# A change to a kernel

A Trainium2 kernel in Tile for eight cores. Each change is traced through the code before it is run; then its result is given, and at the end why.

## The inputs

From the reference program:

~~~python
kernel_name = 'mk_seq_postln_d1_jaxref_r8_26aad3'
_drawn_inputs = setup_float32
def setup_float32(seed: int=0):
    np.random.seed(seed)
    _w = jnp.asarray
    def _L0_attn_setup():
        import jax, jax.numpy as jnp
        import numpy as np
        import math
        NUM_HEADS = 8
        D_HEAD = 128
        DEPTH = 1
        LAMBDA_INIT = 0.8 - 0.6 * math.exp(-0.3 * DEPTH)
        EPS = 1e-05
        key = jax.random.key(0)
        ks = jax.random.split(key, 10)
        B, N, D = (2, 256, 128)
        s = 0.02
        return {'X': jax.random.normal(ks[0], (B, N, D), jnp.float32), 'Wq': jax.random.normal(ks[1], (2 * D_HEAD * NUM_HEADS, D), jnp.float32) * s, 'Wk': jax.random.normal(ks[2], (2 * D_HEAD * NUM_HEADS, D), jnp.float32) * s, 'Wv': jax.random.normal(ks[3], (2 * D_HEAD * NUM_HEADS, D), jnp.float32) * s, 'Wo': jax.random.normal(ks[4], (D, 2 * D_HEAD * NUM_HEADS), jnp.float32) * s, 'lambda_q1': jax.random.normal(ks[5], (NUM_HEADS, D_HEAD), jnp.float32) * 0.1, 'lambda_k1': jax.random.normal(ks[6], (NUM_HEADS, D_HEAD), jnp.float32) * 0.1, 'lambda_q2': jax.random.normal(ks[7], (NUM_HEADS, D_HEAD), jnp.float32) * 0.1, 'lambda_k2': jax.random.normal(ks[8], (NUM_HEADS, D_HEAD), jnp.float32) * 0.1, 'rms_scale': jnp.ones((2 * D_HEAD,), jnp.float32)}
    _L0_attn_in = _L0_attn_setup()
    def _L0_ffn_setup():
        import jax, jax.numpy as jnp
        import numpy as np
        NUM_EXPERTS = 8
        EXPERT_CAPACITY = 2.0
        key = jax.random.key(0)
        k1, k2, k3, k4 = jax.random.split(key, 4)
        B, T, C, H, E = (4, 512, 128, 512, NUM_EXPERTS)
        x = jax.random.normal(k1, (B, T, C), jnp.float32)
        gate_w = jax.random.normal(k2, (C, E), jnp.float32) * 0.02
        w1 = jax.random.normal(k3, (E, C, H), jnp.float32) * 0.02
        w2 = jax.random.normal(k4, (E, H, C), jnp.float32) * 0.02
        return {'x': x, 'gate_w': gate_w, 'w1': w1, 'w2': w2}
    _L0_ffn_in = _L0_ffn_setup()
    _d = {'L0_attn_X': _L0_attn_in['X'], 'L0_attn_Wq': _L0_attn_in['Wq'], 'L0_attn_Wk': _L0_attn_in['Wk'], 'L0_attn_Wv': _L0_attn_in['Wv'], 'L0_attn_Wo': _L0_attn_in['Wo'], 'L0_attn_lambda_q1': _L0_attn_in['lambda_q1'], 'L0_attn_lambda_k1': _L0_attn_in['lambda_k1'], 'L0_attn_lambda_q2': _L0_attn_in['lambda_q2'], 'L0_attn_lambda_k2': _L0_attn_in['lambda_k2'], 'L0_attn_rms_scale': _L0_attn_in['rms_scale'], 'L0_ffn_gate_w': _L0_ffn_in['gate_w'], 'L0_ffn_w1': _L0_ffn_in['w1'], 'L0_ffn_w2': _L0_ffn_in['w2']}
    _x0 = _d['L0_attn_X']
    _d['L0_attn_X'] = jax.random.normal(jax.random.fold_in(jax.random.key(0), 1), (2, 1024, 128), dtype=_x0.dtype)
    del _x0
    return _d
def setup_float32(seed=0):
    import zlib
    import numpy as np
    out = dict(_drawn_inputs(seed))
    spreads = {'L0_attn_rms_scale': (1.0, 0.2)}
    factors = {'L0_attn_lambda_k2': 3.025, 'L0_ffn_gate_w': 5.373, 'L0_ffn_w1': 4.805, 'L0_ffn_w2': 4.739}
    for name, (base, spread) in spreads.items():
        noise = np.random.default_rng([zlib.crc32(name.encode()), seed]).standard_normal(out[name].shape)
        drawn = base * np.exp(spread * noise) if base else spread * noise
        out[name] = jnp.asarray(drawn.astype(out[name].dtype))
    for name, factor in factors.items():
        out[name] = (out[name] * factor).astype(out[name].dtype)
    return out
def setup_inputs():
    return {k: jnp.asarray(v).astype(jnp.bfloat16) for k, v in setup_float32(0).items()}
~~~

## The kernel

This version passes the check below.

~~~python
import math
import concourse.bass as bass
from concourse import mybir
from concourse.libnrt import PhysicalAddress, get_dma_mask_from_physical, logical_to_physical_core_id
from concourse.masks import make_identity
F32 = mybir.dt.float32
F16 = mybir.dt.float16
BF = mybir.dt.bfloat16
ALU = mybir.AluOpType
ACTF = mybir.ActivationFunctionType
ENG = mybir.EngineType
LAMBDA_INIT = 0.8 - 0.6 * math.exp(-0.3)
SCALE = 1.0 / math.sqrt(128.0)
EPS = 1e-5
GROUP = [list(range(8))]
ROUNDS = 4
CAND = 32
S_MIN = 1.0
S_MAX = 32768.0
def input_shard_spec():
    return {"L0_attn_X": ("core_a", None, None)}
def kernel(tc, ins, outs):
    nc = tc.nc
    with tc.manual_schedule(engines={ENG.PE, ENG.Activation, ENG.DVE, ENG.Pool, ENG.SP}):
        kernel_body(tc, nc, ins, outs)
def kernel_body(tc, nc, ins, outs):
    X = ins["L0_attn_X"]
    out = outs[0]
    with tc.sbuf_pool(name="cst", bufs=1) as cst, tc.sbuf_pool(
        name="work", bufs=3
    ) as work, tc.psum_pool(name="pM", bufs=1) as pM:
        wqo = cst.tile([128, 2, 128], BF, name="wqo")
        wko = cst.tile([128, 2, 128], BF, name="wko")
        wvo = cst.tile([128, 2, 128], BF, name="wvo")
        woo = cst.tile([128, 128, 2], BF, name="woo")
        wq0 = cst.tile([128, 2, 128], BF, name="wq0")
        wk0 = cst.tile([128, 2, 128], BF, name="wk0")
        xk = cst.tile([128, 8, 128], BF, name="xk")
        w1 = cst.tile([128, 8, 512], BF, name="w1")
        w2 = cst.tile([128, 8, 4, 128], BF, name="w2")
        gw = cst.tile([128, 8], BF, name="gw")
        gs = cst.tile([128, 2], BF, name="gs")
        lam4 = cst.tile([8, 4, 128], BF, name="lam4")
        Wq, Wk, Wv, Wo = (ins["L0_attn_W" + c] for c in "qkvo")
        pairs = "(p j) d -> p j d"
        z = cst.tile([128, 2, 128], F32, name="z")
        warm = cst.tile([128, 512], BF, name="warm")
        idb = cst.tile([128, 128], BF, name="idb")
        nc.scalar.dma_start(out=xk[:], in_=X[0].rearrange("(p t) d -> p t d", t=8))
        pid_sp = nc.sync.partition_id()
        hrow = bass.ds(pid_sp * 256, 256)
        nc.scalar.dma_start(out=wq0[:], in_=Wq[0:256, :].rearrange(pairs, j=2))
        nc.scalar.dma_start(out=wk0[:], in_=Wk[0:256, :].rearrange(pairs, j=2))
        nc.vector.memset(warm[:], 0.0)
        make_identity(nc, idb[:])
        nc.scalar.preload_act_table_set("natural_log_exp_and_others")
        nc.sync.dma_start(out=wqo[:], in_=Wq[hrow, :].rearrange(pairs, j=2))
        nc.sync.dma_start(out=wko[:], in_=Wk[hrow, :].rearrange(pairs, j=2))
        nc.sync.dma_start(out=gw[:], in_=ins["L0_ffn_gate_w"][:, :])
        nc.sync.dma_start(out=gs[:], in_=ins["L0_attn_rms_scale"].rearrange("(p j) -> p j", j=2))
        nc.sync.dma_start(out=woo[:], in_=Wo[:, hrow].rearrange("d (p j) -> d p j", j=2))
        nc.sync.dma_start(out=wvo[:], in_=Wv[hrow, :].rearrange(pairs, j=2))
        for i, n in enumerate(("lambda_q1", "lambda_k1", "lambda_q2", "lambda_k2")):
            nc.sync.dma_start(out=lam4[:, i], in_=ins["L0_attn_" + n][:, :])
        idf = cst.tile([128, 128], F32, name="idf")
        idh = cst.tile([128, 128], F16, name="idh")
        idc = cst.tile([128, 136], F16, name="idc")
        onesf = cst.tile([128, 128], F32, name="onesf")
        onesb = cst.tile([128, 128], BF, name="onesb")
        onesh = cst.tile([128, 128], F16, name="onesh")
        mhalf = cst.tile([128, 2], F32, name="mhalf")
        epst = cst.tile([128, 1], F32, name="epst")
        xk1 = cst.tile([128, 8, 130], BF, name="xk1")
        nc.vector.memset(onesb[:], 1.0)
        nc.vector.memset(onesf[:], 1.0)
        nc.vector.memset(onesh[:], 1.0)
        nc.vector.memset(mhalf[:], -0.5)
        nc.vector.memset(epst[:], EPS)
        nc.vector.memset(xk1[:, :, 128:130], 1.0)
        ci = cst.tile([128, CAND], mybir.dt.int32, name="ci")
        cand = cst.tile([128, ROUNDS, CAND], F32, name="cand")
        step = cst.tile([128, ROUNDS, CAND], F32, name="step")
        candl = cst.tile([128, CAND + 1], F32, name="candl")
        stepl = [cst.tile([128, CAND + 1], F32, name="stepl%d" % b) for b in range(2)]
        nc.vector.tensor_copy(idf[:], idb[:])
        nc.vector.tensor_copy(idh[:, 0:128], idb[:])
        nc.vector.tensor_scalar(idc[:, 0:128], idb[:], -1.0 / 128, None, op0=ALU.add)
        nc.gpsimd.tensor_copy(xk1[:, 0:4, 0:128], xk[:, 0:4])
        nc.gpsimd.tensor_copy(xk1[:, 4:8, 0:128], xk[:, 4:8])
        allo = cst.tile([128, 2, 2, 4, 128], BF, name="allo")
        xoT = cst.tile([128, 256], BF, name="xoT")
        xT = cst.tile([128, 8, 128], BF, name="xT")
        M0 = cst.tile([128, 256], F16, name="M0")
        ownM = cst.tile([128, 256], F16, name="ownM")
        ownG = cst.tile([128, 264], F16, name="ownG")
        allM = cst.tile([128, 8, 256], F16, name="allM")
        allG = cst.tile([128, 8, 264], F16, name="allG")
        QT = cst.tile([128, 8, 512], F16, name="QT")
        nlam = cst.tile([128, 8], F32, name="nlam")
        acc = cst.tile([128, 2, 136], F32, name="acc")
        gsf = cst.tile([128, 2], F32, name="gsf")
        gwc = cst.tile([128, 8], F32, name="gwc")
        gwl = cst.tile([128, 8], F16, name="gwl")
        woT = cst.tile([128, 2, 136], F16, name="woT")
        rall = cst.tile([128, 8, 2, 2], F32, name="rall")
        okc = cst.tile([128, 1], F32, name="okc")
        flag = cst.tile([1, 1], mybir.dt.int32, name="flag")
        pid = nc.vector.partition_id()
        pid_pool = nc.gpsimd.partition_id()
        own_x = xk[:].rearrange("p (j c) d -> p j c d", j=2)[:, :, bass.ds(pid % 4, 1)].rearrange("p j o d -> p j (o d)")
        x1 = cst.tile([128, 2, 128], F32, name="x1")
        x1b = cst.tile([128, 2, 128], BF, name="x1b")
        x1lo = cst.tile([128, 2, 128], BF, name="x1lo")
        x1T = cst.tile([128, 256], BF, name="x1T")
        p = cst.tile([128, 2, 8], F32, name="p")
        pall = cst.tile([128, 8, 16], F32, name="pall")
        tall = cst.tile([128, 8, 2], F32, name="tall")
        wm = cst.tile([128, 2, 8], F32, name="wm")
        st = cst.tile([128, 2, 6], F32, name="st")
        mv = cst.tile([128, 2, 2], F32, name="mv")
        rstd = cst.tile([128, 2], F32, name="rstd")
        fin = cst.tile([128, 2, 128], BF, name="fin")
        def rstd_of(j):
            nc.scalar.activation(rstd[:, j : j + 1], mv[:, j, 1:2], ACTF.Ln, bias=epst[:])
            nc.scalar.activation(rstd[:, j : j + 1], rstd[:, j : j + 1], ACTF.Exp, scale=-0.5)
        mxn = cst.tile([128, 2], F32, name="mxn")
        gd = cst.tile([128, 2, 8], F32, name="gd")
        se = cst.tile([128, 2], F32, name="se")
        pe = cst.tile([128, 2, 8], F32, name="pe")
        def gate_max(j):
            nc.vector.tensor_reduce(mxn[:, j : j + 1], acc[:, j, 128:136], axis=mybir.AxisListType.X, op=ALU.max)
        def gate_sub(j):
            nc.vector.tensor_scalar(gd[:, j], acc[:, j, 128:136], mxn[:, j : j + 1], None, op0=ALU.subtract)
        def gate_exp(j):
            nc.scalar.activation(
                pe[:, j], gd[:, j], ACTF.Exp, scale=rstd[:, j : j + 1], accum_out=se[:, j : j + 1]
            )
        def x1b_of(j):
            nc.vector.tensor_scalar(x1b[:, j], acc[:, j, 0:128], rstd[:, j : j + 1], None, op0=ALU.mult)
        def x1T_of(j, t):
            nc.tensor.transpose(t[:], x1b[:, j], idb[:])
            nc.vector.tensor_copy(x1T[:, j * 128 : j * 128 + 128], t[:])
        def gate_p(j):
            nc.vector.reciprocal(se[:, j : j + 1], se[:, j : j + 1])
            nc.vector.tensor_scalar(p[:, j], pe[:, j], se[:, j : j + 1], None, op0=ALU.mult)
        ve = cst.tile([128, 1], F32, name="ve")
        vj = cst.tile([128, 128], F32, name="vj")
        gt = cst.tile([128, 8], F32, name="gt")
        gq = cst.tile([128, 8], F32, name="gq")
        def gate_half(j):
            nc.vector.tensor_scalar(
                gd[:, j], acc[:, j, 128:136], mxn[:, j : j + 1], 0.5, op0=ALU.subtract, op1=ALU.mult
            )
        def rstd_pool(j):
            nc.vector.tensor_tensor_reduce(
                out=vj[:], in0=acc[:, j, 0:128], in1=acc[:, j, 0:128], scale=1.0 / 128, scalar=EPS,
                op0=ALU.mult, op1=ALU.add, accum_out=ve[:],
            )
            nc.gpsimd.tensor_tensor(rstd[:, j : j + 1], ve[:], mhalf[:, 0:1], op=ALU.pow)
        def gate_tanh(j):
            nc.scalar.activation(gt[:], gd[:, j], ACTF.Tanh, scale=rstd[:, j : j + 1])
            nc.vector.tensor_scalar(gq[:], gt[:], -1.0, 1.0, op0=ALU.mult, op1=ALU.add)
            nc.vector.reciprocal(gq[:], gq[:])
            nc.vector.scalar_tensor_tensor(
                out=pe[:, j], in0=gt[:], scalar=1.0, in1=gq[:], op0=ALU.add, op1=ALU.mult, accum_out=se[:, j : j + 1]
            )
        EARLY = 8
        SOON = (1, 2, 3, 4, 0, 5)
        hps = {}
        hts = {}
        def f1_mm(e, j, half=None):
            if (e, j) not in hps:
                pool, tag = (pM, "mB") if (e, j) == (0, 0) else (py, "Y") if j == 0 and 4 <= e < 7 else (ph, "h")
                hps[e, j] = pool.tile([128, 4, 128], F32, tag=tag, name="h")
            for k in range(4) if half is None else (2 * half, 2 * half + 1):
                nc.tensor.matmul(
                    hps[e, j][:, k], lhsT=w1[:, e, bass.ds(k, 128, 4)], rhs=x1T[:, j * 128 : j * 128 + 128],
                    start=True, stop=True,
                )
        def f1_gelu(e, j):
            hts[e, j] = work.tile([128, 4, 128], BF, tag="hT", bufs=16, name="hT")
            nc.scalar.activation(hts[e, j][:], hps[e, j][:], ACTF.Gelu)
        def norm(rs, lam, us, js, P):
            t1 = {}
            for j in js:
                nc.vector.reciprocal(rs[:, j], us[j][:, :, 128])
            for j in js:
                t1[j] = work.tile([128, 128], F32, tag="t1%d" % j, name="t1")
                nc.vector.tensor_scalar(
                    t1[j][:], us[j][:, 1, 0:128], rs[:, j, 1:2], lam, op0=ALU.mult, op1=ALU.mult
                )
            for j in js:
                nc.vector.scalar_tensor_tensor(
                    out=P[:, j], in0=us[j][:, 0, 0:128], scalar=rs[:, j, 0:1], in1=t1[j][:],
                    op0=ALU.mult, op1=ALU.add,
                )
        def fmisc(shape, dt):
            v = hps[2, 0][:].rearrange("p k n -> p (k n)").bitcast(dt)
            if len(shape) == 2:
                return v[:, 0 : shape[1]]
            return v[:, 0 : shape[1] * shape[2]].rearrange("p (a b) -> p a b", a=shape[1])
        def safe_attention(x1p):
            with tc.sbuf_pool(name="fb", bufs=1) as fb:
                nc.scalar.preload_act_table_set("natural_log_exp_and_others")
                xTf = fb.tile([128, 8, 128], F32, name="xTf")
                xoTf = fb.tile([128, 256], F32, name="xoTf")
                nc.vector.tensor_copy(xTf[:], xT[:])
                nc.vector.tensor_copy(xoTf[:], xoT[:])
                t = fmisc([128, 2, 128], F32)
                for j in range(2):
                    nc.tensor.matmul(
                        t[:, j], lhsT=xoT[:, j * 128 : j * 128 + 128], rhs=idc[:, 0:128], start=True, stop=True
                    )
                nc.vector.tensor_copy(acc[:, :, 0:128], t)
                t = fmisc([128, 2, 8], F32)
                for j in range(2):
                    nc.tensor.matmul(
                        t[:, j], lhsT=xoTf[:, j * 128 : j * 128 + 128], rhs=gwc[:], start=True, stop=True
                    )
                nc.vector.tensor_copy(acc[:, :, 128:136], t[:])
                with tc.For_i(0, 8, 1) as h:
                    rows = bass.ds(h * 256, 256)
                    wq = fb.tile([128, 2, 128], BF, tag="wq", name="wq")
                    wk = fb.tile([128, 2, 128], BF, tag="wk", name="wk")
                    nc.sync.dma_start(out=wq[:], in_=Wq[rows, :].rearrange("(m p) d -> p m d", m=2))
                    nc.sync.dma_start(out=wk[:], in_=Wk[rows, :].rearrange("(m p) d -> p m d", m=2))
                    us = fb.tile([128, 2, 2, 129], F32, tag="us", name="us")
                    with tc.For_i(0, 2, 1) as m:
                        wqm = fb.tile([128, 128], BF, tag="wqm", name="wqm")
                        wkm = fb.tile([128, 128], BF, tag="wkm", name="wkm")
                        nc.vector.tensor_copy(wqm[:], wq[:, bass.ds(m, 1)].rearrange("p o d -> p (o d)"))
                        nc.vector.tensor_copy(wkm[:], wk[:, bass.ds(m, 1)].rearrange("p o d -> p (o d)"))
                        Mf = fb.tile([128, 128], F32, tag="Mf", name="Mf")
                        Qf = fb.tile([128, 128], F32, tag="Qf", name="Qf")
                        t = fmisc([128, 128], F32)
                        nc.tensor.matmul(t[:], lhsT=wqm[:], rhs=wkm[:], start=True, stop=True)
                        nc.vector.tensor_copy(Mf[:], t[:])
                        with tc.For_i(0, 2, 1) as j:
                            xj = fb.tile([128, 128], F32, tag="xj", name="xj")
                            nc.vector.tensor_copy(xj[:], xoTf[:, bass.ds(j * 128, 128)])
                            t = fmisc([128, 128], F32)
                            nc.tensor.matmul(t[:], lhsT=Mf[:], rhs=xj[:], start=True, stop=True)
                            nc.vector.tensor_copy(Qf[:], t[:])
                            s = [hps[k, 0][:].rearrange("p k n -> p (k n)") for k in (0, 3)]
                            for k in range(2):
                                nc.tensor.matmul(
                                    s[k], lhsT=Qf[:],
                                    rhs=xTf[:, 4 * k : 4 * k + 4].rearrange("p t q -> p (t q)"), start=True, stop=True,
                                )
                            mx2 = fb.tile([128, 2], F32, tag="mx2", name="mx2")
                            mx = fb.tile([128, 1], F32, tag="mx", name="mx")
                            e = fb.tile([128, 8, 128], F16, tag="e", name="fe")
                            eT = fb.tile([128, 8, 128], F16, tag="eT", name="feT")
                            for k in range(2):
                                nc.vector.tensor_reduce(mx2[:, k : k + 1], s[k], axis=mybir.AxisListType.X, op=ALU.max)
                            nc.vector.tensor_reduce(mx[:], mx2[:], axis=mybir.AxisListType.X, op=ALU.max)
                            nc.vector.tensor_scalar(mx[:], mx[:], -SCALE, None, op0=ALU.mult)
                            for k in range(2):
                                nc.scalar.activation(
                                    e[:, 4 * k : 4 * k + 4].rearrange("p t q -> p (t q)"), s[k], ACTF.Exp, scale=SCALE,
                                    bias=mx[:],
                                )
                            t = fmisc([128, 8, 128], F16)
                            for k in range(8):
                                nc.tensor.transpose(t[:, k], e[:, k], idh[:, 0:128])
                            nc.vector.tensor_copy(eT[:], t[:])
                            u = fmisc([128, 129], F32)
                            for k in range(8):
                                nc.tensor.matmul(
                                    u[:], lhsT=eT[:, k], rhs=xk1[:, k, 0:129], start=(k == 0), stop=(k == 7)
                                )
                            nc.vector.tensor_copy(us[:, bass.ds(j, 1), bass.ds(m, 1)].rearrange("p o m f -> p (o m f)"), u[:])
                    P = fb.tile([128, 2, 128], F16, tag="P", name="fP")
                    PT = fb.tile([128, 2, 128], F16, tag="PT", name="fPT")
                    ss = fb.tile([128, 2], F32, tag="ss", name="fss")
                    junk = fb.tile([128, 128], F32, tag="junk", name="fjunk")
                    rs = fb.tile([128, 2, 2], F32, tag="rs", name="frs")
                    lam = fb.tile([128, 1], F32, tag="lam", name="flam")
                    nc.vector.tensor_copy(lam[:], nlam[:, bass.ds(h, 1)])
                    norm(rs, lam[:], [us[:, j] for j in range(2)], (0, 1), P)
                    t = fmisc([128, 2, 128], F16)
                    for j in range(2):
                        nc.tensor.transpose(t[:, j], P[:, j], idh[:, 0:128])
                    nc.vector.tensor_copy(PT[:], t[:])
                    for j in range(2):
                        gn = fmisc([128, 264], F32)
                        nc.tensor.matmul(
                            gn[:], lhsT=PT[:, j], rhs=allG[:, bass.ds(h, 1)].rearrange("p o f -> p (o f)"),
                            start=True, stop=True,
                        )
                        nc.vector.tensor_tensor_reduce(
                            out=junk[:], in0=gn[:, 0:128], in1=P[:, j], scale=1.0 / 256, scalar=EPS,
                            op0=ALU.mult, op1=ALU.add, accum_out=ss[:, j : j + 1],
                        )
                        nc.scalar.activation(ss[:, j : j + 1], ss[:, j : j + 1], ACTF.Ln)
                        nc.scalar.activation(ss[:, j : j + 1], ss[:, j : j + 1], ACTF.Exp, scale=-0.5)
                        nc.vector.scalar_tensor_tensor(
                            out=acc[:, j], in0=gn[:, 128:264], scalar=ss[:, j : j + 1], in1=acc[:, j],
                            op0=ALU.mult, op1=ALU.add,
                        )
                for j in range(2):
                    nc.vector.bn_stats(st[:, j], acc[:, j, 0:128])
                    nc.vector.bn_aggr(mv[:, j], st[:, j])
                for j in range(2):
                    gate_max(j)
                    gate_sub(j)
                    rstd_of(j)
                    x1b_of(j)
                    gate_exp(j)
                    gate_p(j)
                    if j:
                        nc.tensor.transpose(x1p[:], x1b[:, j], idb[:])
                    else:
                        x1T_of(j, fmisc([128, 128], BF))
                nc.scalar.preload_act_table_set("gelu_and_others")
                for e in SOON:
                    for k in range(4):
                        nc.tensor.matmul(
                            hps[2, 0][:, k], lhsT=w1[:, e, bass.ds(k, 128, 4)], rhs=x1T[:, 0:128], start=True, stop=True
                        )
                    nc.scalar.activation(hts[e, 0][:], hps[2, 0][:], ACTF.Gelu)
                for e in range(EARLY):
                    if e not in SOON:
                        f1_mm(e, 0)
        def misc(shape, dt, tag="mA", name="misc"):
            return pM.tile(shape, dt, tag=tag, name=name)
        with tc.psum_pool(name="pS", bufs=3) as pS, tc.psum_pool(name="pU", bufs=3) as pU:
            def heat(n, cols=512):
                t = pU.tile([128, 512], F32, tag="U", name="heat") if cols == 256 else misc([128, 512], F32, "mA")
                for _ in range(n):
                    nc.tensor.matmul(t[:, 0:cols], lhsT=warm[:, 0:128], rhs=warm[:, 0:cols], start=True, stop=True)
            def maps(dst, wq, wk, ts):
                for j in range(2):
                    for m in range(2):
                        nc.tensor.matmul(
                            ts[m][:], lhsT=wq[m * 64 : m * 64 + 64, j], rhs=wk[m * 64 : m * 64 + 64, j],
                            start=(j == 0), stop=(j == 1),
                        )
                nc.scalar.copy(dst[:, 0:128], ts[0][:])
                nc.vector.tensor_copy(dst[:, 128:256], ts[1][:])
            def own_maps():
                maps(ownM, wqo, wko, [pU.tile([128, 128], F32, tag="U", name="pmap") for _ in range(2)])
            def own_gate():
                nc.vector.tensor_copy(gsf[:], gs[:])
                t = misc([128, 8], F32, tag="mB", name="pgm")
                nc.tensor.matmul(t[:], lhsT=onesb[:], rhs=gw[:], start=True, stop=True)
                nc.vector.scalar_tensor_tensor(
                    out=gwc[:], in0=t[:], scalar=-1.0 / 128, in1=gw[:], op0=ALU.mult, op1=ALU.add
                )
                nc.vector.tensor_copy(idc[:, 128:136], gwc[:])
            def own_wo():
                t = misc([128, 2, 136], F32, tag="mA", name="pwo")
                for j in range(2):
                    nc.tensor.matmul(t[:, j], lhsT=woo[:, :, j], rhs=idc[:], start=True, stop=True)
                for j in range(2):
                    nc.vector.tensor_scalar(
                        woT[:, j], t[:, j], gsf[:, j : j + 1], 1.0 - LAMBDA_INIT, op0=ALU.mult, op1=ALU.mult
                    )
            def own_gn():
                t = misc([128, 264], F32, tag="mB", name="pgn")
                for j in range(2):
                    nc.tensor.matmul(t[:, 0:128], lhsT=wvo[:, j], rhs=wvo[:, j], start=(j == 0), stop=(j == 1))
                for j in range(2):
                    nc.tensor.matmul(t[:, 128:264], lhsT=wvo[:, j], rhs=woT[:, j], start=(j == 0), stop=(j == 1))
                nc.vector.tensor_copy(ownG[:], t[:])
            pid_pe = nc.tensor.partition_id()
            heat(7, 256)
            tq = pS.tile([128, 2, 128], BF, tag="S", name="pxo")
            for j in range(2):
                nc.tensor.transpose(
                    tq[:, j], xk[:, bass.ds(pid_pe % 4 + 4 * j, 1), :].rearrange("p o d -> p (o d)"), idb[:]
                )
            nc.vector.tensor_copy(xoT[:], tq[:].rearrange("p j q -> p (j q)"))
            tk = [pS.tile([128, 4, 128], BF, tag="S", name="pxk") for _ in range(2)]
            def keys(k0):
                for k in (k0, k0 + 1):
                    nc.tensor.transpose(tk[k0 // 4][:, k % 4], xk[:, k], idb[:])
            keys(0)
            nc.scalar.copy(xT[:, 0:2], tk[0][:, 0:2])
            maps(M0, wq0, wk0, [misc([128, 128], F32, tag=tag, name="pmap") for tag in ("mA", "mB")])
            own_maps()
            def emit_q(h, src):
                if h == 0:
                    for m, eng in ((0, nc.vector.tensor_copy), (1, nc.scalar.copy)):
                        t = misc([128, 256], F32, tag="mA" if m == 0 else "mB", name="pq0")
                        nc.tensor.matmul(
                            t[:], lhsT=src[:, m * 128 : m * 128 + 128], rhs=xoT[:], start=True, stop=True
                        )
                        eng(QT[:, h, m * 256 : m * 256 + 256], t[:])
                    return
                t = pS.tile([128, 512], F32, tag="S", name="pq")
                for m in range(2):
                    nc.tensor.matmul(
                        t[:, m * 256 : m * 256 + 256], lhsT=src[:, m * 128 : m * 128 + 128], rhs=xoT[:],
                        start=True, stop=True,
                    )
                nc.vector.tensor_copy(QT[:, h], t[:])
            emit_q(0, M0)
            keys(2)
            nc.scalar.copy(xT[:, 2:4], tk[0][:, 2:4])
            keys(4)
            keys(6)
            nc.vector.tensor_copy(xT[:, 4:8], tk[1][:])
            ls = cst.tile([8, 2], F32, name="ls")
            le = cst.tile([8, 2], F32, name="le")
            def lam_a():
                pr = work.tile([8, 128], F32, name="pr")
                for i in range(2):
                    nc.vector.tensor_tensor_reduce(
                        out=pr[:], in0=lam4[:, 2 * i], in1=lam4[:, 2 * i + 1], scale=1.0, scalar=0.0,
                        op0=ALU.mult, op1=ALU.add, accum_out=ls[:, i : i + 1],
                    )
                nc.scalar.activation(le[:], ls[:], ACTF.Exp)
                nc.vector.tensor_tensor(gwl[:], gwc[:], idc[:, 128:136], op=ALU.subtract)
            def lam_b():
                nl8 = cst.tile([8, 1], F32, name="nl8")
                nc.vector.scalar_tensor_tensor(
                    out=nl8[:], in0=le[:, 1:2], scalar=-LAMBDA_INIT, in1=le[:, 0:1], op0=ALU.add, op1=ALU.subtract
                )
                dl = cst.tile([8, 8], F32, name="dl")
                nc.vector.tensor_scalar(dl[:], idf[0:8, 0:8], nl8[:], None, op0=ALU.mult)
                return dl
            def lam_c(dl):
                t = misc([128, 280], F32, name="plam")
                nc.tensor.matmul(t[:, 0:8], lhsT=onesf[0:8, :], rhs=dl[:], start=True, stop=True)
                for j in range(2):
                    xo = xoT[:, j * 128 : j * 128 + 128]
                    a = t[:, 8 + 136 * j : 144 + 136 * j]
                    nc.tensor.matmul(a, lhsT=xo, rhs=idc[:], start=True, stop=False, skip_group_check=True)
                    nc.tensor.matmul(a[:, 128:136], lhsT=xo, rhs=gwl[:], start=False, stop=True, skip_group_check=True)
                nc.vector.tensor_copy(nlam[:], t[:, 0:8])
                nc.vector.tensor_copy(acc[:].rearrange("p j f -> p (j f)"), t[:, 8:280])
            U = {}
            E = {}
            PP = {}
            def unit_of(i):
                j, r = divmod(i - 8, 28)
                return 1 + r // 4, j, r % 4
            def qk(i):
                s = pS.tile([128, 512], F32, tag="S", name="S")
                if i < 8:
                    nc.tensor.matmul(s[:], lhsT=xT[:, i], rhs=QT[:, 0], start=True, stop=True)
                else:
                    h, j, u = unit_of(i)
                    qv = QT[:, h].rearrange("p (m j q) -> p m j q", m=2, j=2)[:, :, j]
                    for k in range(2):
                        nc.tensor.matmul(
                            s[:, k * 256 : k * 256 + 256].rearrange("p (m q) -> p m q", m=2),
                            lhsT=xT[:, 2 * u + k], rhs=qv, start=True, stop=True,
                        )
                e = work.tile([128, 4, 128], F16, tag="E", bufs=8, name="E")
                nc.scalar.activation(e[:].rearrange("p a q -> p (a q)"), s[:], ACTF.Exp, scale=SCALE)
                E[i] = e
            def pv(i):
                if i < 8:
                    h, u = 0, i
                    todo = [(j, m, i, m * 2 + j) for j in range(2) for m in range(2)]
                else:
                    h, j, u = unit_of(i)
                    todo = [(j, m, 2 * u + k, k * 2 + m) for k in range(2) for m in range(2)]
                if u == 0:
                    for j in sorted({x[0] for x in todo}):
                        U[h, j] = pU.tile([128, 2, 129], F32, tag="U", name="U")
                e = E.pop(i)
                for j, m, k, a in todo:
                    nc.tensor.matmul(
                        U[h, j][:, m], lhsT=e[:, a], rhs=xk1[:, k, 0:129],
                        start=(k == 0 and m == 0), stop=(k == 7 and m == 1), skip_group_check=True,
                    )
            def u_norm(h, j):
                P = work.tile([128, 2, 128], F16, tag="P", name="P")
                norm(rall[:, h], nlam[:, h : h + 1], {j: U[h, j][:]}, (j,), P)
                PP[h, j] = [P[:, j]]
            def u_t(h, j, tag="mA", eng=nc.scalar.copy):
                tp = (py if tag == "Y" else pM).tile([128, 128], F16, tag=tag, name="tp")
                nc.tensor.transpose(tp[:], PP[h, j][0], idh[:, 0:128])
                PT = work.tile([128, 128], F16, tag="PT", name="PT")
                eng(PT[:], tp[:])
                PP[h, j].append(PT)
            def u_gn(h, j, tag="mB"):
                if (h, j) in ((0, 1), (5, 1)):
                    gn = pU.tile([128, 264], F32, tag="U", name="gn")
                elif tag == "Y":
                    gn = py.tile([128, 264], F32, tag="Y", name="gn")
                else:
                    gn = misc([128, 264], F32, tag=tag, name="gn")
                nc.tensor.matmul(gn[:], lhsT=PP[h, j][1][:], rhs=allG[:, h], start=True, stop=True)
                PP[h, j].append(gn)
            def u_ss(h, j, eng="pool"):
                eng = "act" if (h, j) == (5, 1) else eng
                P, PT, gn = PP[h, j]
                ss = work.tile([128, 1], F32, tag="ss", name="ss")
                junk = work.tile([128, 128], F32, tag="junk", name="junk")
                nc.vector.tensor_tensor_reduce(
                    out=junk[:], in0=gn[:, 0:128], in1=P, scale=1.0 / 256, scalar=EPS,
                    op0=ALU.mult, op1=ALU.add, accum_out=ss[:],
                )
                PP[h, j].append(ss)
                if eng == "pool":
                    u_r(h, j, eng)
            def u_r(h, j, eng="act"):
                ss = PP[h, j].pop()
                r = work.tile([128, 1], F32, tag="r", name="r")
                if eng == "pool":
                    nc.gpsimd.tensor_tensor(r[:], ss[:], mhalf[:, 0:1], op=ALU.pow)
                else:
                    nc.scalar.activation(r[:], ss[:], ACTF.Ln)
                    nc.scalar.activation(r[:], r[:], ACTF.Exp, scale=-0.5)
                PP[h, j].append(r)
            def u_acc(h, j):
                P, PT, gn, r = PP[h, j]
                nc.vector.scalar_tensor_tensor(
                    out=acc[:, j], in0=gn[:, 128:264], scalar=r[:], in1=acc[:, j], op0=ALU.mult, op1=ALU.add,
                )
            UNITS = [(0, 0), (0, 1)] + [(h, j) for j in range(2) for h in range(1, 8)]
            STAGES = {}
            def at(i, f, k):
                STAGES.setdefault(i, []).append((f, UNITS[k]))
            for k in range(16):
                e = 4 * k + 6
                n, t, g, a = e, e + 5, e + 7, e + 9
                if k < 2:
                    n, t, g, a = ((12, 14, 16, 19), (14, 18, 20, 22))[k]
                if k == 13:
                    t, g, a = 61, 63, 99
                for slot, fs in ((n, (u_norm,)), (t, (u_t,)), (g, (u_gn, u_ss)), (a, (u_acc,))):
                    if slot < 64:
                        for f in fs:
                            at(slot, f, k)
            NT = 64
            LAG = 3
            for i in range(NT):
                qk(i)
                if i == 1:
                    own_gate()
                if i == 2:
                    own_wo()
                if i == 4:
                    own_gn()
                    with tc.collective(replica_groups=GROUP, shared_outs=[allM[:], allG[:]], sems=2) as cc:
                        rm, rg = cc.sems
                        cc.remote_dma_broadcast_einops(allM[:], ownM[:], remote_sem=rm, repeat="R p f -> S p R f")
                        cc.remote_dma_broadcast_einops(allG[:], ownG[:], remote_sem=rg, repeat="R p f -> S p R f")
                        cc.wait_inc(rm, 16, acquire=[allM[:]])
                        cc.wait_inc(rg, 16, acquire=[allG[:]])
                    nc.gpsimd.iota(ci[:], [[1, CAND]], base=1, channel_multiplier=0)
                    for r in range(ROUNDS):
                        nc.gpsimd.tensor_scalar(cand[:, r], ci[:], float(CAND) ** -(r + 1), None, op0=ALU.mult)
                        nc.gpsimd.memset(step[:, r], float(CAND) ** -(r + 1))
                    nc.gpsimd.memset(candl[:, CAND:], -4.0)
                    nc.gpsimd.tensor_copy(candl[:, 0:CAND], cand[:, ROUNDS - 1])
                    for t in stepl:
                        nc.gpsimd.memset(t[:], float(CAND) ** -ROUNDS)
                    nc.gpsimd.memset(allo[:], 0.0)
                if i == 7:
                    lam_a()
                if i == 9:
                    dl = lam_b()
                if i == 11:
                    lam_c(dl)
                if i >= LAG:
                    pv(i - LAG)
                for f, (h, j) in STAGES.get(i, ()):
                    f(h, j)
                if i == 5:
                    emit_q(1, allM[:, 1])
                if i >= 9 and i % 4 == 1 and i < 33:
                    emit_q((i - 1) // 4, allM[:, (i - 1) // 4])
                if i == 48:
                    nc.vector.bn_stats(st[:, 0], acc[:, 0, 0:128])
                    gate_max(0)
                if i == 49:
                    nc.vector.bn_aggr(mv[:, 0], st[:, 0])
                    gate_sub(0)
                if i == 50:
                    rstd_of(0)
                if i == 51:
                    x1b_of(0)
                    gate_exp(0)
                if i == 53:
                    x1T_of(0, misc([128, 128], BF, tag="mA", name="x1p"))
                    gate_p(0)
                if i % 4 < 2 and i >= 36:
                    for _ in range(3):
                        nc.vector.memset(z[0:1, 0, 0:1], 0.0)
                if i == 12:
                    nc.vector.memset(w1[0:1, 0, 0:1], 0.0)
                    nc.vector.memset(w2[0:1, 0, 0, 0:1], 0.0)
                    nc.sync.dma_start(out=w1[:], in_=ins["L0_ffn_w1"].rearrange("e c h -> c e h"))
                    nc.sync.dma_start(out=w2[:], in_=ins["L0_ffn_w2"].rearrange("e (p k) c -> p e k c", k=4))
            pv(NT - 3)
            pv(NT - 2)
            pv(NT - 1)
            u_t(6, 1)
            nc.scalar.preload_act_table_set("gelu_and_others")
            u_r(5, 1, "pool")
            u_norm(7, 1)
            u_gn(6, 1)
        with tc.psum_pool(name="ph", bufs=3, reuse_waits="tile") as ph, tc.psum_pool(
            name="py", bufs=3, reuse_waits="tile"
        ) as py:
            f1_mm(1, 0)
            u_t(7, 1, "Y")
            f1_gelu(1, 0)
            u_ss(6, 1, "act")
            u_r(6, 1, "pool")
            u_acc(5, 1)
            f1_mm(2, 0)
            f1_gelu(2, 0)
            f1_mm(3, 0)
            f1_gelu(3, 0)
            u_gn(7, 1, "Y")
            f1_mm(4, 0)
            f1_gelu(4, 0)
            okr = work.tile([128, 32], F32, name="okr")
            rv = rall[:].rearrange("p h j m -> p (h j m)")
            nc.vector.tensor_scalar(okr[:], rv, 1.0 / S_MAX, None, op0=ALU.is_ge)
            nc.vector.scalar_tensor_tensor(
                out=okr[:], in0=rv, scalar=1.0 / S_MIN, in1=okr[:], op0=ALU.is_le, op1=ALU.mult, accum_out=okc[:]
            )
            okp = misc([1, 1], F32, tag="mA", name="okp")
            nc.tensor.matmul(okp[:], lhsT=okc[:], rhs=onesf[:, 0:1], start=True, stop=True)
            u_ss(7, 1, "act")
            u_r(7, 1, "pool")
            u_acc(6, 1)
            nc.vector.tensor_scalar(flag[:], okp[:], 128 * 32 - 0.5, None, op0=ALU.is_lt)
            u_acc(7, 1)
            f1_mm(0, 0)
            f1_gelu(0, 0)
            rstd_pool(1)
            gate_max(1)
            gate_half(1)
            unsafe = nc.values_load(flag[0:1, 0:1], min_val=0, max_val=1)
            f1_mm(5, 0)
            f1_gelu(5, 0)
            f1_mm(6, 0)
            f1_mm(7, 0)
            heat(3)
            x1b_of(1)
            gate_tanh(1)
            gate_p(1)
            x1p = misc([128, 128], BF, tag="mA", name="x1p")
            nc.tensor.transpose(x1p[:], x1b[:, 1], idb[:])
            with tc.If(unsafe > 0, preferred_fallthrough_block=True):
                safe_attention(x1p)
            nc.vector.tensor_copy(x1T[:, 128:256], x1p[:])
            with tc.collective(replica_groups=GROUP, shared_outs=[pall[:]], sems=1) as cc:
                (recv,) = cc.sems
                cc.remote_dma_broadcast_einops(
                    pall[:], p[:].rearrange("p j e -> p (j e)"), remote_sem=recv, repeat="R p f -> S p R f"
                )
                cc.wait_inc(recv, 16, acquire=[pall[:]])
            Y, YT = {}, {}
            TILES = (
                (((0, 0), (1, 0), (2, 0)), "Y"),
                (((3, 0), (4, 0)), "Y"),
                (((5, 0), (6, 0), (7, 0), (0, 1)), "Y"),
                (((1, 1), (2, 1), (3, 1), (4, 1)), "h"),
                (((5, 1), (6, 1), (7, 1)), "h"),
            )
            def f2(e, j, half):
                if (e, j) not in Y:
                    es, tag = next((es, tag) for es, tag in TILES if (e, j) in es)
                    pool = py if tag == "Y" else ph
                    t = pool.tile([128, len(es), 128], F32, tag=tag, name="Y")
                    for k, x in enumerate(es):
                        YT[x] = t[:, k:]
                        Y[x] = t[:, k]
                y = Y[e, j]
                for k in (2 * half, 2 * half + 1):
                    nc.tensor.matmul(y, lhsT=hts[e, j][:, k], rhs=w2[:, e, k], start=(k == 0), stop=(k == 3))
            resid = {}
            base = {}
            kks = {}
            cmps = {}
            later = {}
            def probs(b, i):
                return pall[:].rearrange("p r (j e) -> p (r j) e", j=2)[:, 8 * b : 8 * b + 8, bass.ds(i, 1)]
            def search_cmp(r, b):
                n = CAND + (r + 1 == ROUNDS)
                cmp = cmps[b] = work.tile([128, 8, n], F16, tag="cmp%d%d" % (b, n), name="cmp")
                cd = (cand[:, r] if n == CAND else candl[:]).unsqueeze(1).to_broadcast([128, 8, n])
                if r < 2:
                    v = probs(b, pid).to_broadcast([128, 8, n])
                else:
                    v = resid[b][:].unsqueeze(2).to_broadcast([128, 8, n])
                if r == 0:
                    nc.vector.tensor_tensor(cmp[:], v, cd, op=ALU.is_ge)
                    return
                k = kks[b]
                o = 1 - b
                if o in later:
                    ro, ko = later.pop(o)
                    new = work.tile([128, 8], F32, tag="resid%d" % o, name="resid")
                    old = probs(o, pid).rearrange("p k o -> p (k o)") if ro == 1 else resid[o][:]
                    nc.vector.tensor_scalar(new[:], old, ko[:], None, op0=ALU.subtract)
                    resid[o] = new
                nc.vector.scalar_tensor_tensor(
                    out=cmp[:], in0=v, scalar=k[:], in1=cd, op0=ALU.subtract, op1=ALU.is_ge
                )
                if r + 1 < ROUNDS:
                    later[b] = (r, k)
                if r == 1:
                    base[b] = k
                else:
                    ks = work.tile([128, 1], F32, tag="ks%d" % b, name="ks") if r + 1 < ROUNDS else stepl[b][:, CAND:]
                    nc.gpsimd.tensor_tensor(ks[:], k[:], base[b][:], op=ALU.add)
                    base[b] = ks
            def search_cnt(r, b):
                cmp = cmps[b]
                last = r + 1 == ROUNDS
                n = CAND + last
                cnt = misc([128, n], F32, "m" + "AB"[b])[:]
                for k in range(8):
                    nc.tensor.matmul(cnt, lhsT=onesh[:], rhs=cmp[:, k], start=(k == 0), stop=(k == 7))
                kk = kks[b] = None if last else work.tile([128, 1], F32, tag="kk%d" % b, bufs=ROUNDS, name="kk")
                cj = work.tile([128, n], F32, tag="cj%d" % n, name="cj")
                nc.vector.scalar_tensor_tensor(
                    out=cj[:], in0=cnt, scalar=255.5, in1=stepl[b][:] if last else step[:, r], op0=ALU.is_ge,
                    op1=ALU.mult, accum_out=thr2[:, b : b + 1] if last else kk[:],
                )
            thr2 = cst.tile([128, 2], F32, name="thr2")
            def thresholds():
                with tc.collective(replica_groups=GROUP, shared_outs=[tall[:]], sems=1) as cc:
                    (recv,) = cc.sems
                    cc.remote_dma_broadcast_einops(tall[:], thr2[:], remote_sem=recv, repeat="R p f -> S p R f")
                    cc.wait_inc(recv, 16, acquire=[tall[:]])
            def weights():
                tv = tall[:, :, bass.ds(pid // 4, 1)].rearrange("p e o -> p o e").to_broadcast([128, 2, 8])
                nc.vector.tensor_tensor(wm[:], p[:], tv, op=ALU.is_ge)
                nc.vector.tensor_tensor(wm[:], wm[:], p[:], op=ALU.mult)
            st2 = work.tile([128, 2, 6], F32, tag="st", name="st2")
            mv2 = work.tile([128, 2, 2], F32, tag="mv", name="mv2")
            rstd2 = work.tile([128, 2], F32, name="rstd2")
            zp, YW, begun = {}, {}, set()
            def weigh(j, es, eng):
                if j not in zp:
                    zp[j] = misc([128, 128], F32, "m" + "AB"[j])
                yw = work.tile([128, len(es), 128], BF, tag="yw", bufs=6, name="yw")
                for k, e in enumerate(es):
                    YW[e, j] = yw[:, k]
                if eng == "act":
                    for k, e in enumerate(es):
                        nc.scalar.activation(yw[:, k], Y[e, j], ACTF.Copy, scale=wm[:, j, e : e + 1])
                else:
                    nc.vector.tensor_tensor(
                        yw[:], YT[es[0], j][:, 0 : len(es)],
                        wm[:, j, es[0] : es[0] + len(es)].unsqueeze(2).to_broadcast([128, len(es), 128]), op=ALU.mult,
                    )
            def add_up(j, terms, last=False):
                for i, t in enumerate(terms):
                    nc.tensor.matmul(
                        zp[j][:], lhsT=idb[:], rhs=t, start=(j not in begun),
                        stop=(last and i == len(terms) - 1), skip_group_check=True,
                    )
                    begun.add(j)
            def ln_stats(j):
                nc.vector.bn_stats(st2[:, j], zp[j][:])
                nc.vector.bn_aggr(mv2[:, j], st2[:, j])
            def ln_rstd(j):
                nc.scalar.activation(
                    rstd2[:, j : j + 1], mv2[:, j, 1:2], ACTF.Abs_reciprocal_sqrt, bias=epst[:]
                )
            def ln_out(j):
                nc.vector.tensor_scalar(
                    fin[:, j], zp[j][:], mv2[:, j, 0:1], rstd2[:, j : j + 1], op0=ALU.subtract, op1=ALU.mult
                )
            for j in range(2):
                nc.gpsimd.tensor_scalar(x1[:, j], acc[:, j, 0:128], rstd[:, j : j + 1], None, op0=ALU.mult)
                nc.gpsimd.tensor_tensor(x1lo[:, j], x1[:, j], x1b[:, j], op=ALU.subtract)
            search_cmp(0, 0)
            search_cmp(0, 1)
            for e in range(EARLY):
                if e not in SOON:
                    f1_gelu(e, 0)
            n1, n2, n3 = 2 * EARLY, 0, 0
            for c in "yyyyyyyyyyyyffcfffcfffcffycffycffycffycycyyyyyyyyyyyyyyy":
                if c == "f":
                    f1_mm(n1 // 2 % 8, n1 // 16, n1 % 2)
                    if n1 % 2:
                        f1_gelu(n1 // 2 % 8, n1 // 16)
                    n1 += 1
                elif c == "c":
                    r, b = divmod(n3, 2)
                    search_cnt(r, b)
                    n3 += 1
                    if r + 1 < ROUNDS:
                        search_cmp(r + 1, b)
                    if n3 == 2 * ROUNDS:
                        thresholds()
                elif c == "y":
                    j, e = divmod(n2 // 2, 8)
                    f2(e, j, n2 % 2)
                    n2 += 1
            nc.scalar.preload_act_table_set("abs_reciprocal_sqrt_and_small")
            weights()
            weigh(0, (0, 1, 2), "dve")
            weigh(0, (5, 6, 7), "act")
            weigh(0, (3, 4), "dve")
            weigh(1, (0,), "act")
            weigh(1, (1, 2, 3, 4), "dve")
            weigh(1, (5, 6, 7), "act")
            for j in range(2):
                add_up(j, (x1b[:, j], x1lo[:, j]))
            add_up(0, [YW[e, 0] for e in (0, 1, 2, 5, 6, 7, 3, 4)], True)
            add_up(1, [YW[e, 1] for e in range(8)], True)
            nc.vector.bn_stats(st2[:, 0], zp[0][:])
            nc.vector.bn_aggr(mv2[:, 0], st2[:, 0])
            ln_rstd(0)
            nc.vector.bn_stats(st2[:, 1], zp[1][:])
            ln_out(0)
            nc.vector.bn_aggr(mv2[:, 1], st2[:, 1])
            ln_rstd(1)
            ln_out(1)
        parts = [(j, slice(0, 128)) for j in range(2)]
        with tc.collective(replica_groups=GROUP, shared_outs=[allo[:]], sems=len(parts)) as cc:
            for arm in tc.SwitchCoreId([ENG.Pool]):
                rank = arm.logical % 8
                chip = [
                    PhysicalAddress.from_phys(
                        logical_to_physical_core_id(arm.logical - rank + r, arm.node_id_4), node_id=arm.node_id_4
                    )
                    for r in range(8)
                ]
                masks = [get_dma_mask_from_physical(c.phys, chip[0].phys) for c in chip]
                for (j, part), sem in zip(parts, cc.sems):
                    cc.remote_dma(
                        allo[part, rank // 4, j, rank % 4], fin[part, j], remote_sem=sem, pid=chip[0].pnc,
                        routing_id=chip[0].rid, dma_engine_mask=masks[rank],
                    )
                if rank == 0:
                    for (j, part), sem in zip(parts, cc.sems):
                        cc.wait_inc(sem, sum(bin(m).count("1") for m in masks), acquire=[allo[part, :, j]])
        rows = out.rearrange("b (p j c) d -> p b j (c d)", j=2, c=4)
        for i, (j, part) in enumerate(parts):
            eng = nc.scalar if i % 2 else nc.sync
            eng.dma_start(out=rows[part, :, j], in_=allo[part, :, j].rearrange("p b c d -> p b (c d)"))
~~~

## The check

Each version is built for the chip and then run in the instruction-level simulator with its race detector on. The run must end, and the outputs must be finite and agree with the reference within bounds. A version can fail by a data race, a semaphore race, a deadlock, NaN or inf, wrong values, a read of memory that it has not written, or a refusal by the build. The simulator fills memory that was never written with NaN and refuses most reads of bytes that still belong to an earlier tile. Tile gives a tile its slot at its first write; tiles of one tag take their slots in the order in which the code first writes them, while other ready work may be reordered; a deadlock over slots is found when the kernel is built.

## Change 1, to the kernel above

~~~diff
--- before.py
+++ after.py
@@ -137,6 +137,9 @@
             )
         def x1b_of(j):
             nc.vector.tensor_scalar(x1b[:, j], acc[:, j, 0:128], rstd[:, j : j + 1], None, op0=ALU.mult)
+        def x1lo_of(j):
+            nc.gpsimd.tensor_scalar(x1[:, j], acc[:, j, 0:128], rstd[:, j : j + 1], None, op0=ALU.mult)
+            nc.gpsimd.tensor_tensor(x1lo[:, j], x1[:, j], x1b[:, j], op=ALU.subtract)
         def x1T_of(j, t):
             nc.tensor.transpose(t[:], x1b[:, j], idb[:])
             nc.vector.tensor_copy(x1T[:, j * 128 : j * 128 + 128], t[:])
@@ -306,6 +309,7 @@
                     gate_sub(j)
                     rstd_of(j)
                     x1b_of(j)
+                    x1lo_of(j)
                     gate_exp(j)
                     gate_p(j)
                     if j:
@@ -576,6 +580,7 @@
                     rstd_of(0)
                 if i == 51:
                     x1b_of(0)
+                    x1lo_of(0)
                     gate_exp(0)
                 if i == 53:
                     x1T_of(0, misc([128, 128], BF, tag="mA", name="x1p"))
@@ -600,9 +605,9 @@
             name="py", bufs=3, reuse_waits="tile"
         ) as py:
             f1_mm(1, 0)
-            u_t(7, 1, "Y")
+            u_ss(6, 1, "act")
+            u_t(7, 1, "Y", nc.vector.tensor_copy)
             f1_gelu(1, 0)
-            u_ss(6, 1, "act")
             u_r(6, 1, "pool")
             u_acc(5, 1)
             f1_mm(2, 0)
@@ -632,12 +637,13 @@
             gate_half(1)
             unsafe = nc.values_load(flag[0:1, 0:1], min_val=0, max_val=1)
             f1_mm(5, 0)
-            f1_gelu(5, 0)
             f1_mm(6, 0)
             f1_mm(7, 0)
             heat(3)
             x1b_of(1)
+            x1lo_of(1)
             gate_tanh(1)
+            f1_gelu(5, 0)
             gate_p(1)
             x1p = misc([128, 128], BF, tag="mA", name="x1p")
             nc.tensor.transpose(x1p[:], x1b[:, 1], idb[:])
@@ -765,9 +771,6 @@
                 nc.vector.tensor_scalar(
                     fin[:, j], zp[j][:], mv2[:, j, 0:1], rstd2[:, j : j + 1], op0=ALU.subtract, op1=ALU.mult
                 )
-            for j in range(2):
-                nc.gpsimd.tensor_scalar(x1[:, j], acc[:, j, 0:128], rstd[:, j : j + 1], None, op0=ALU.mult)
-                nc.gpsimd.tensor_tensor(x1lo[:, j], x1[:, j], x1b[:, j], op=ALU.subtract)
             search_cmp(0, 0)
             search_cmp(0, 1)
             for e in range(EARLY):
~~~

### Trace

1. The hunks in order:
 - New `x1lo_of(j)`: two Pool ops, reading `acc`, `rstd` and `x1b`, writing `x1` and `x1lo` (SBUF).
 - `safe_attention`: `x1lo_of(j)` after `x1b_of(j)`, inside the `If`.
 - Slot 51: `x1lo_of(0)` after `x1b_of(0)`.
 - Head of the second phase: `u_ss(6, 1, "act")` goes before `u_t(7, 1, "Y", nc.vector.tensor_copy)`, whose copy moves from ACT to DVE; tags `Y`, `mB`, `PT`, `ss`, `junk`.
 - `f1_gelu(5, 0)` goes behind `gate_tanh(1)`; `x1lo_of(1)` follows `x1b_of(1)`.
 - The late Pool loop over `j` is removed.

2. Operands. `acc`, `x1` and `rstd` are F32 in SBUF; `x1b` and `x1lo` are BF in SBUF. The Trainium skill's PSUM page bars GpSimd from PSUM, and no operand lies there. The copy `eng(PT[:], tp[:])` reads F16 PSUM and writes F16 SBUF on DVE, a read that page allows. Legal.

3. Is `acc[:, 0]` final at slot 51? The last unit of row 0 is (7,0), k=8: e=38, `u_acc` at 47. `rstd_of(0)` comes at 50, and `x1b_of(0)` precedes `x1lo_of(0)`. Later `u_acc(h, 1)` calls touch `acc[:, 1]`, so only `safe_attention` rewrites row 0. For row 1, `u_acc(7, 1)` precedes `rstd_pool(1)`, which precedes `x1b_of(1)` and `x1lo_of(1)`. All sources have writers.

4. Is the Pool's own read of `x1` ordered? GpSimd program order is no barrier between Q7 cores, but each core rereads its own 16 partitions here, and Tile also tracks the dependency on `x1`. Closed.

5. Does the fallback leave stale `x1lo`? Inside the `If`, `acc`, `rstd` and `x1b` are rewritten; without the removed loop, `x1lo` must be rewritten too, and the added line does that for j=0 and 1, after `rstd_of(j)` and `x1b_of(j)`. It sits outside the three `For_i` loops. Pool now has work in the branch; `nc.values_load(flag[0:1, 0:1], ...)` names no engine restriction, and `flag` is written earlier by DVE. The engine default of that call is not printed. The first overwrite of `acc` in the branch follows Pool's read in `x1lo_of(1)`, a WAR dependency for Tile. Both paths define the value `add_up` reads.

6. Can the DVE copy deadlock? DVE now runs `u_ss(6,1)`, copy of `tp`, then `u_acc(5,1)`. If `tp` needed the bank of `gn(5,1)`, the transpose would wait for `u_acc(5,1)`, which sits behind the copy: a cycle. So the `U` tiles must be counted, three slots in rotation:
 - heat 0, pmap 1, pmap 2, U(0,0) 0, U(0,1) 1, U(1,0) 2, U(2,0) 0, U(3,0) 1, `gn(0,1)` 2.
 - U(4,0) 0, U(5,0) 1, U(6,0) 2, U(7,0) 0, U(1,1) 1, U(2,1) 2, U(3,1) 0, U(4,1) 1, U(5,1) 2.
 - U(6,1) 0 at loop trip 59; at trip 63 `pv(60)` makes U(7,1) 1, then the stage makes `gn(5,1)` 2.

7. With `pS` three banks and `pU` three, then `ph` three and `py` three, `py` lies over `pU`. Its `Y` tiles in order: `tp` slot 0, `gn(7,1)` slot 1, `h(4,0)` slot 2. Slot 0 held U(6,1), last read by `u_norm(6,1)` at trip 62 (k=14, e=62), ahead on DVE. `gn(5,1)` is under `h(4,0)`, written after `u_acc(5,1)` in the code. With `reuse_waits="tile"` the transpose does not wait on `u_acc(5,1)`. No cycle.

8. `u_ss(6,1)` first: its `gn` was multiplied by `u_gn(6, 1)` before the phase. The list `PP[6,1]` holds P, PT, gn, then ss; `u_r(6, 1, "pool")` still pops ss later. Tags `ss`, `junk`, `PT` and `r` keep their own order. Bank `mB` is next written by `f1_mm(0, 0)`, after `u_acc(6,1)`. Closed.

9. `f1_gelu(5,0)` later: does PE wait on it in between? `h(5,0)` takes Y slot 0 (after the DVE copy of `tp`), `h(6,0)` slot 1 after `u_acc(7,1)`, `h(7,0)` the `h` slot freed by `f1_gelu(1,0)`; heat and `x1p` use `mA`. None needs that gelu. ACT's `gate_tanh(1)` needs DVE's `gate_half(1)` and Pool's `rstd`, both issued earlier. `hts[5,0]` still exists before the `If`, where `SOON` includes 5. Its Y slot goes next to (3,0),(4,0) in `f2`, after the gelu.

10. Pool queue: `x1lo_of(1)` waits on DVE's `x1b_of(1)`, which waits on Pool's earlier `pow`. Forward only.

11. No fault is found. The riskiest new access is the DVE read of `tp` ahead of `u_acc(5, 1)`; it closes by `u_t(7, 1, "Y", ...)` being the first `Y` tile, over U(6,1). The residual doubt is Pool work in the `If`. The forecast is a pass.

Verdict before the run: it passes the check (chance of passing: 90 in 100).

### Result

The version deadlocked.

~~~text
concourse.bass_interp.DeadlockException: Deadlock detected!
Core 0, ins I-1247, BassTilePoolBoundary (release boundary of pool pU) from kernel.py::331 deadlocked waiting for instruction I-1271, InstTensorScalarPtr from kernel.py::516 to complete in instruction I-1247
Core 0, ins I-1247, BassTilePoolBoundary (release boundary of pool pU) from kernel.py::331 deadlocked waiting for instruction I-3385, BassTileRelease from test.py::541 to start in instruction I-1247
Core 0, ins I-1252, BassTilePoolBoundary (alloc boundary of pool py) from kernel.py::604 deadlocked waiting for instruction I-1247, BassTilePoolBoundary (release boundary of pool pU) from kernel.py::331 to start in instruction I-1252
Core 0, ins I-1264, InstMatmult from kernel.py::480 deadlocked waiting for instruction I-1252, BassTilePoolBoundary (alloc boundary of pool py) from kernel.py::604 to complete in instruction I-1264
Core 0, ins I-1266, InstTensorCopy from kernel.py::482 deadlocked waiting for instruction I-1252, BassTilePoolBoundary (alloc boundary of pool py) from kernel.py::604 to complete in instruction I-1266
Core 0, ins I-1266, InstTensorCopy from kernel.py::482 deadlocked waiting for instruction I-1264, InstMatmult from kernel.py::480 to complete in instruction I-1266
Core 0, ins I-1271, InstTensorScalarPtr from kernel.py::516 deadlocked waiting for instruction I-1266, InstTensorCopy from kernel.py::482 to start in instruction I-1271
Core 0, ins I-1273, InstMatmult from kernel.py::179 deadlocked waiting for instruction I-1264, InstMatmult from kernel.py::480 to start in instruction I-1273
Core 0, ins I-1274, InstMatmult from kernel.py::179 deadlocked waiting for instruction I-1273, InstMatmult from 
~~~

## Trying a fix

The cut message closes a cycle. `py`'s alloc boundary I-1252 waits for `pU`'s release boundary I-1247, which waits for I-1271, the `scalar_tensor_tensor` of `u_acc(5, 1)`. That reads `gn(5,1)`, a tile of `pU`. The `tp` transpose I-1264 waits for I-1252, the DVE copy I-1266 waits for I-1264, and I-1271 stands behind I-1266 on DVE. Step 7 took `reuse_waits="tile"` to spare the first `Y` tile this wait; the boundary imposes it whatever slot `tp` takes. The changed line is `u_t(7, 1, "Y", nc.vector.tensor_copy)`: with the copy on ACT, `u_acc(5, 1)` was free to run. A repair must put every DVE reader of `pU` ahead of that copy. Moving `u_acc(5, 1)` there keeps the copy on DVE and the early `u_ss(6, 1, "act")`; no other `Y` evacuation precedes it.

~~~diff
--- before.py
+++ after.py
@@ -607,8 +607,8 @@
             f1_mm(1, 0)
             u_ss(6, 1, "act")
+            u_acc(5, 1)
             u_t(7, 1, "Y", nc.vector.tensor_copy)
             f1_gelu(1, 0)
             u_r(6, 1, "pool")
-            u_acc(5, 1)
             f1_mm(2, 0)
             f1_gelu(2, 0)
~~~

`u_acc(5, 1)` needs `gn(5,1)`, the Pool `pow` of `u_r(5, 1, "pool")` and the sum that `u_acc(4, 1)` left in `acc[:, 1]`, all issued in the first phase, so `pU` can be released before DVE reaches the copy. `u_ss(6, 1, "act")` reads bank `mB`, filled by `u_gn(6, 1)` earlier on PE. The order of the additions into `acc[:, 1]` is unchanged. What remains is a fault hidden behind the deadlock, chiefly Pool work inside the `If` or the later `f1_gelu(5, 0)`; neither shows a cycle. Chance of passing: 90 in 100.

The patched version passed the check.

The run confirms that the reordered DVE queue passes the check; the patched version was not run on a chip. The patch cures the fault and keeps the change whole. It gives up running the copy of `tp` ahead of `u_acc(5, 1)`. "A repair must put every DVE reader" is too strong: the copy back on ACT would also break the cycle. "whatever slot `tp` takes" goes beyond the message, which shows one case.

## Why change 1 failed

The deciding rule comes from the message: despite `reuse_waits="tile"`, the first `py` tile waits here for the release boundary of `pU`, and so for the last reader of that pool. `gn(5,1)` lies there because of `if (h, j) in ((0, 1), (5, 1)):`. Before the change `u_t` used its default `eng=nc.scalar.copy`, so DVE could run `u_acc(5, 1)` while ACT waited for the transpose.

On a chip. The build stops while the instructions are being ordered, so no program exists and nothing reaches a chip.

The trace in hindsight. Steps 6 and 7 went wrong. Step 6 found the right edge, `u_acc(5,1)` behind the copy of `tp`, but made the cycle depend on `tp` sharing the bank of `gn(5,1)`. Step 7 then closed it: "With `reuse_waits="tile"` the transpose does not wait on `u_acc(5,1)`." That took the meaning of an argument from its name; no printed line defines it. The count of `U` tiles recounts correctly as a rotation, but a rotation of slots and a `py` laid over `pU` in the same order were assumed as well.

The printed code gave the safer question: with `pU` closing and `py` opening, is any reader of a `pU` tile queued behind an instruction that needs `py`? `u_acc(5, 1)` was, once the copy moved to DVE.

Step 11 named this as the riskiest access and rested its closure on the same assumption. Step 9's slot claims concern reuse inside one pool and rest on the rotation alone; the patched version keeps `f1_gelu(5, 0)` in its later place and passes, so that place closes no cycle.

To carry over. When an instruction that needs a newly opened PSUM pool moves to another engine or forward in its queue, check that no instruction for which the release of the closing pool waits stands behind it, on that queue or through another engine. Do not let `reuse_waits="tile"` close that check by slot arithmetic.
